# A change to a kernel

A Trainium2 kernel in raw Bass. Each change is traced through the code before it is run; then its result is given, and at the end why.

## The inputs

From the reference program:

~~~python
kernel_name = 'mk_gnn_resnorm_d2_gnn_r16_3ba587'
~~~

The reference program's inputs, by name, type and shape:

~~~text
x: float32 [625, 512]
src: int32 [20625]
dst: int32 [20625]
edge_type_2: int32 [20625]
L0_gnn_W: float32 [512, 512]
L0_gnn_b: float32 [512]
L0_gnn_gamma: float32 [512]
L0_gnn_beta: float32 [512]
L1_gnn_basis1: float32 [30, 512, 512]
L1_gnn_att1: float32 [2, 30]
L1_gnn_gate_w1: float32 [2, 512, 1]
L1_gnn_root1: float32 [512, 512]
L1_gnn_bias1: float32 [512]
L1_gnn_basis2: float32 [30, 512, 512]
L1_gnn_att2: float32 [2, 30]
L1_gnn_gate_w2: float32 [2, 512, 1]
L1_gnn_root2: float32 [512, 512]
L1_gnn_bias2: float32 [512]
~~~

## The kernel

This version passes the check below. Parts that the changes do not touch are left out, as marked.

~~~python
from contextlib import ExitStack
import numpy as np
import concourse.bass as bass
from concourse import mybir
F32 = mybir.dt.float32
F32R = mybir.dt.float32r
F16 = mybir.dt.float16
BF16 = mybir.dt.bfloat16
U16 = mybir.dt.uint16
I32 = mybir.dt.int32
ALU = mybir.AluOpType
ACT = mybir.ActivationFunctionType
AX = mybir.AxisListType
P = 128
N = 625
D = 512
E = 20625
NB = 30
R = 2
PC = 125
NC = N // PC
KC = D // P
N2 = N + 1
HALF = ((0, 320), (320, N2 - 320))
T = -(-E // P)
G = 6
NG = T // G
# ... lines 28 to 30 left out
ROWS = T // 2
MAXW = -(-N // W)
assert T == NG * G and T == 2 * ROWS and G % 2 == 0
KB = 4
PB = NB * KB
CH = 8
SUB = 4
RING = 4
OH = 10
WBLK = 6
EPS = 1e-5
def gnn_block(nc, x, src, dst, etype, W0, b0, gamma, beta,
              basis1, att1, gate1, root1, bias1, basis2, att2, gate2, root2, bias2, out):
    ctx = ExitStack()
    def sem(name):
        return ctx.enter_context(nc.semaphore(name))
    def sb(name, shape, dt, scope=ctx):
        return scope.enter_context(nc.sbuf_tensor(name, shape, dt))
# ... lines 49 to 63 left out
    with ctx:
        reg_r = share([("basis_ring", [P, RING, SUB, D], F32)], [("res", [PC, NC, D], F32)])
        ring, res = reg_r["basis_ring"], reg_r["res"]
# ... lines 67 to 74 left out
        w0_raw, xw, rows_i, BB = (reg_b[n] for n in ("w0_raw", "xw", "rows_i", "BB"))
# ... lines 76 to 78 left out
        B, edgeT, key, key2, base_b, beyond, hlT = (
            reg_x[n] for n in ("B", "edgeT", "key", "key2", "base_b", "beyond", "hlT"))
# ... lines 81 to 87 left out
        xT_full, xT_lo, xT_hi, z, AT, dinv_b, diag, root1_raw, x_sum, root1_lo, root1_hi, zg = (
            reg_z[n] for n in ("xT_full", "xT_lo", "xT_hi", "z", "AT", "dinv_b", "diag", "root1_raw", "x_sum", "root1_lo", "root1_hi", "zg"))
# ... lines 90 to 93 left out
        w0T_full, w0T_lo, w0T_hi, hf, r1T, root2_raw, root2_lo, root2_hi = (
            reg_q[n] for n in ("w0T_full", "w0T_lo", "w0T_hi", "hf", "r1T", "root2_raw", "root2_lo", "root2_hi"))
        xs = sb("xs", [PC, NC, D], F32)
# ... lines 97 to 100 left out
        ident = sb("ident", [P, P], F32)
        ident16 = sb("ident16", [P, P], BF16)
        iota_f = sb("iota_f", [P, 640], F16)
        ones_r = sb("ones_r", [PC, P], F32R)
# ... lines 105 to 113 left out
        S = sb("S", [PB, 2, SUB, 32], F32)
        gw = sb("gw", [P, 2, KC, R], F32)
        gw_hl = sb("gw_hl", [P, 2, KC, 2, R], F32R)
        pair_sum = sb("pair_sum", [2 * R, R], F32)
        vec0 = sb("vec0", [P, 3, KC], F32)
        bias1_q = sb("bias1_q", [P, KC], F32)
        deg = sb("deg", [PC, NC], F32)
        mhalf = sb("mhalf", [P, NC], F32)
        dinv_p = sb("dinv_p", [PC, NC], F32)
        bst = sb("bst", [P, KC, 2, 6], F32)
        bag = sb("bag", [P, KC, 2], F32)
        bn = sb("bn", [P, 4, KC], F32)
# ... lines 126 to 138 stand in the diff
        w_hi, w_lo = sem("w_hi"), sem("w_lo")
        w_moved = [sem(f"w_moved{i}") for i in range(2)]
# ... lines 141 to 145 left out
        main_full = sem("main_full")
        free_act, free_dve = sem("free_act"), sem("free_dve")
        vchain = sem("vchain")
# ... lines 149 to 156 left out
        in_lo, in_hi = sem("in_lo"), sem("in_hi")
        xw_ready = sem("xw_ready")
        at_ready, dinv_ready = sem("at_ready"), sem("dinv_ready")
        z_hi, z_ready = sem("z_hi"), sem("z_ready")
        deg_ready, diag_ready = sem("deg_ready"), sem("diag_ready")
        var_ready, rstd_ready = sem("var_ready"), sem("rstd_ready")
        bn_ready, gelu_done = sem("bn_ready"), sem("gelu_done")
        bb_ready = sem("bb_ready")
        x1_ready = sem("x1_ready")
        t_hi, t_ready = sem("t_hi"), sem("t_ready")
        root_hi, root_ready = sem("root_hi"), sem("root_ready")
# ... lines 168 to 171 left out
        h_sum = sem("h_sum")
        o_ready, out_done = sem("o_ready"), sem("out_done")
        x_pe = {}
        uses, releaser = {}, []
        def use(name, by):
            uses[name] = len(releaser)
            releaser.append(by)
# ... lines 179 to 182 left out
        turned = [("xT", 0)] + [("w0T", k) for k in range(KC)] + [("xT", c) for c in range(1, NC)]
        for name in turned:
            use(name, "act")
        for c in range(NC):
            use(("xw", c), "act")
# ... lines 188 to 206 stand in the diff
            for c in range(NC):
                for r in range(R):
                    use(("Z", L, c, r), "dve")
# ... lines 210 to 217 stand in the diff
        def bank(name):
            return psM[:, uses[name] % 4, :]
        def wait_full(eng, name):
            eng.wait_ge(main_full, uses[name] + 1)
        def release(ins, name, by):
            assert releaser[uses[name]] == by
            ins.then_inc(free_act if by == "act" else free_dve, 1)
        def wait_free(pe, name):
            before = uses[name] - 4
            if before >= 0:
                by = releaser[before]
                pe.wait_ge(free_act if by == "act" else free_dve, releaser[:before + 1].count(by))
        def natural(ap):
            return ap.rearrange("p (k c u) -> p c u k", k=KB, c=KC)
        def in_q(ap):
            return ap.rearrange("p (c u k) -> p c u k", k=KB, c=KC)
        def q_as_natural(ap):
            return ap.rearrange("p (c u k) -> p k c u", k=KB, c=KC)
# ... lines 236 to 243 stand in the diff
            whole = E // (2 * P)
            eng.dma_start(rows_i[0:whole, a], v[0:whole * 2 * P].rearrange("(t h e) -> t h e", h=2, e=P)) \
                .then_inc(edges_in, 16)
            eng.dma_start(rows_i[whole:ROWS, a].rearrange("t h e -> t (h e)")[:, 0:E - whole * 2 * P],
# ... lines 248 to 250 left out
        def _(sp):
# ... lines 252 to 263 left out
            def move(cc):
                L, c = cc // CH, cc % CH
                sp.wait_ge(w_lo, cc + 1)
                if L * KC + c // 2 >= WBLK:
                    sp.wait_ge(main_full, uses[("Z", 0, NC - 1, R - 1)] + 1)
                elif L * KC + c // 2 >= 4:
                    sp.wait_ge(adj_used, T)
                for r in range(R):
                    for j in range(4):
                        sp.dma_start(w_block(L, c // 2)[64 * (c % 2) + 16 * j:64 * (c % 2) + 16 * j + 16, r]
                                     .bitcast(F32),
                                     stage[32 * j + 16 * r:32 * j + 16 * r + 16, cc % 2].bitcast(F32)
                                     ).then_inc(w_moved[cc % 2], 16)
            for n in range(2 * CH * SUB):
                load(n)
                if n % SUB == SUB - 1:
                    if 0 < n // SUB <= FIRST_LATE:
                        move(n // SUB - 1)
                    elif n // SUB > FIRST_LATE + 1:
                        move(n // SUB - 2)
            move(2 * CH - 2)
            move(2 * CH - 1)
            for c in range(NC):
                sp.wait_ge(o_ready, c + 1)
                sp.dma_start(out.rearrange("(c p) o -> p c o", p=PC)[:, c], xs[:, c]).then_inc(out_done, 16)
            sp.wait_ge(out_done, 16 * NC)
        @block.gpsimd
        def _(pool):
            chained = [0]
            def link(ins):
                chained[0] += 1
                ins.then_inc(pchain, 1)
                pool.wait_ge(pchain, chained[0])
# ... lines 297 to 309 left out
            def diff(g):
                n = min(G, T - g * G)
                if g >= 2:
                    pool.wait_ge(win_ready, g - 1)
                nc.gpsimd.tensor_tensor(
                    oh_diff[:, g % 2, 0:n * WIN].rearrange("p (t w) -> p t w", t=n),
                    iota_f[:, 0:WIN].unsqueeze(1).broadcast_to([P, n, WIN]),
                    key[:, g * G:g * G + n].unsqueeze(2).broadcast_to([P, n, WIN]),
                    ALU.subtract).then_inc(diff_ready, 1)
            pool.wait_ge(consts, 6)
# ... lines 320 to 358 stand in the diff
                    .then_inc(root2_in, 16)
# ... lines 360 to 366 stand in the diff
            last = [None]
# ... lines 368 to 371 left out
            def done():
                last[0].then_inc(main_full, 1)
            def basis_part(n):
                cc, g = n // SUB, n % SUB
                if n == 0:
                    pe.wait_ge(ident_in, 2)
                if g == 0 and cc >= 2:
                    pe.wait_ge(w_lo, cc - 1)
                pe.wait_ge(basis_in[n % RING], 16 * (n // RING + 1))
                for j in range(4):
# ... lines 382 to 390 stand in the diff
                wait_free(pe, ("edge", a))
# ... lines 392 to 399 left out
            done()
            pe.wait_ge(base_ready, 1)
# ... lines 402 to 408 stand in the diff
                    if what == "xT":
                        last[0] = nc.tensor.transpose(bank(("xT", c))[:, k * PC:(k + 1) * PC],
# ... lines 411 to 415 left out
            def xw_part(i):
                c, k = i // KC, i % KC
                n = slice(c * PC, (c + 1) * PC)
                pe.wait_ge(in_lo, 2 + k if c == 0 else 1 + KC + c)
                if k == 0:
                    wait_free(pe, ("xw", c))
                mm3(bank(("xw", c))[0:PC, :], xT_hi[:, k, n], xT_lo[:, k, n], w0T_hi[:, k], w0T_lo[:, k],
# ... lines 423 to 430 stand in the diff
                n = min(G, T - g * G)
                for j in range(n):
                    t = g * G + j
                    pe.wait_ge(src_ready, t + 1)
                    for c in range(NC):
                        m = nc.tensor.matmul(psE[0:PC, g % 2, c * WIN:(c + 1) * WIN],
# ... lines 437 to 439 left out
                                             skip_group_check=True)
# ... lines 441 to 450 stand in the diff
                    with pe.Fori(0, T) as t:
                        pe.wait_ge(gen_ready, r * T + t + 1)
                        for c in range(NC):
                            m = nc.tensor.matmul(psE[0:PC, 0, c * WIN:(c + 1) * WIN], oh_src[:, 0, c * PC:(c + 1) * PC],
# ... lines 455 to 467 stand in the diff
                for c in range(c0, c1):
# ... lines 469 to 474 stand in the diff
                    for s in range(NC):
                        pe.wait_ge(z_ready, s + 1)
                        for i in range(2):
                            last[0] = nc.tensor.matmul(bank(("agg0", f, h))[:, 0:n], z[:, i, s, f * P:(f + 1) * P],
# ... lines 479 to 493 stand in the diff
                for f in range(KC):
# ... lines 495 to 525 stand in the diff
                            last[0] = nc.tensor.matmul(bank(("gate_rows", L, h))[0:2 * R, 0:n],
# ... lines 527 to 530 left out
                for b in range(2):
                    pe.wait_ge(w_moved[b], 128 * (CH // 2) * (L + 1))
                for c in range(NC):
                    n = slice(c * PC, (c + 1) * PC)
                    for r in range(R):
# ... lines 536 to 541 left out
                        if (c, r) == (0, 0):
                            pe.wait_ge(gate_rows_ready, 2 * (L + 1))
                            wait_free(pe, ("gate", L))
                            for d in range(NC):
                                last[0] = nc.tensor.matmul(bank(("gate", L))[0:PC, R * d:R * d + R],
# ... lines 547 to 558 stand in the diff
                            pe.wait_ge(zg_ready, R * (d + 1))
                        for r in range(R):
                            at = (d * R + r) * N + a
                            for i in range(2):
                                last[0] = nc.tensor.matmul(bank(("h", f, h))[:, 0:n], zg[:, i, d, r, f * P:(f + 1) * P],
# ... lines 564 to 571 stand in the diff
                if c == 0:
                    pe.wait_ge(root_ready, KC + 1)
# ... lines 574 to 587 left out
        def _(act):
# ... lines 589 to 594 left out
            def link(ins):
                chained[0] += 1
                ins.then_inc(achain, 1)
                act.wait_ge(achain, chained[0])
            def w_part(cc):
                act.wait_ge(basis_used, SUB * (cc + 1))
                if cc >= 2:
                    act.wait_ge(w_moved[cc % 2], 128 * (cc // 2))
                hi, full = stage[:, cc % 2, 0, :], psW[:, cc % 2, :]
                if cc < CH:
                    hi, full = in_q(hi), natural(full)
                nc.scalar.activation(hi, full, ACT.Copy).then_inc(w_hi, 1)
            def window(g):
                n = min(G, T - g * G) * WIN
                act.wait_ge(diff_ready, g + 1)
                link(nc.scalar.activation(oh_diff[:, g % 2, 0:n], oh_diff[:, g % 2, 0:n], ACT.Abs))
                if g >= 2:
                    act.wait_ge(adj_used, G * (g - 1))
                nc.scalar.activation(oh_win[:, g % 2, 0:n], oh_diff[:, g % 2, 0:n], ACT.Relu,
                                     bias=ones_f[:, 0:1], scale=-1.0).then_inc(win_ready, 1)
            def parts(full, hi, ps, name):
                wait_full(act, name)
                nc.scalar.activation(hi, ps, ACT.Copy).then_inc(achain, 1)
# ... lines 618 to 620 left out
                chained[0] += 1
                act.wait_ge(achain, chained[0])
# ... lines 623 to 640 stand in the diff
                    release(nc.scalar.activation(xw[:, c, :], bank(("xw", c))[0:PC, :], ACT.Copy), ("xw", c), "act")
# ... lines 642 to 645 left out
            act.wait_ge(free_act, releaser[:uses[("xw", NC - 1)] + 1].count("act"))
            act.wait_ge(dinv_ready, 1)
# ... lines 648 to 681 stand in the diff
                    ins = nc.scalar.activation(gate_rows[:, a:a + n], bank(("gate_rows", L, h))[0:2 * R, 0:n], ACT.Copy)
                    link(ins)
                    act.sem_inc(free_act, 1)
                    act.sem_inc(gate_rows_ready, 1)
# ... lines 686 to 689 left out
                act.sem_inc(free_act, 1)
                act.sem_inc(gate_ready, 1)
                for c in range(NC):
                    for r in range(R):
# ... lines 694 to 712 stand in the diff
            chained = [0]
            def link(ins):
                chained[0] += 1
                ins.then_inc(vchain, 1)
                dve.wait_ge(vchain, chained[0])
            v = nc.vector
            dve.wait_ge(consts, 4)
            v.tensor_copy(ident16[:], ident[:]).then_inc(ident_in, 1)
# ... lines 721 to 767 left out
            def w_part(cc):
                dve.wait_ge(w_hi, cc + 1)
                lo, full, hi = stage[:, cc % 2, 1, :], psW[:, cc % 2, :], stage[:, cc % 2, 0, :].bitcast(F32)
                if cc < CH:
                    lo, full, hi = in_q(lo), natural(full), in_q(hi)
                v.tensor_tensor(lo, full, hi, ALU.subtract).then_inc(w_lo, 1)
# ... lines 774 to 792 left out
            with dve.If(more > 0):
# ... lines 794 to 797 left out
                with dve.Fori(0, more) as r:
# ... lines 799 to 811 left out
                    with dve.Fori(0, T) as t:
# ... lines 813 to 818 left out
                        to = B[:, :, :, bass.ds(at, W)]
                        dve.wait_ge(gen_used, r * T + t + 1)
# ... lines 821 to 835 stand in the diff
            dve.sem_inc(deg_ready, 1)
            dve.wait_ge(dinv_ready, 1)
# ... lines 838 to 899 stand in the diff
                                      hlT[:, 0, :, n].bitcast(F32), ALU.subtract)
# ... lines 901 to 909 stand in the diff
                    for r in range(R):
                        u = (L * NC + c) * R + r
                        dve.wait_ge(zg_hi, u + 1)
                        link(v.scalar_tensor_tensor(out=zg[:, 1, c, r, :], in0=bank(("Z", L, c, r))[0:PC, :],
                                                    scalar=gate[:, L, c, r:r + 1], in1=zg[:, 0, c, r, :].bitcast(F32),
# ... lines 915 to 940 stand in the diff
            for c in range(NC):
                t = res[:, c, :].rearrange("p (k c u) -> p k c u", k=KB, c=KC)
                link(v.tensor_tensor(t, q_as_natural(xs[:, c, :]),
                                     bias2_b[:].rearrange("p (k c u) -> p k c u", k=KB, c=KC), ALU.add))
                wait_full(dve, ("out", c))
# ... lines 946 to 955 stand in the diff
def kernel(**inputs):
# ... lines 957 to 960 left out
    for name in _INS:
        a = np.ascontiguousarray(inputs[name])
        arrays[f"in_{name}_dram"] = a
        args.append(nc.dram_tensor(f"in_{name}_dram", a.shape, mybir.dt.from_np(a.dtype), kind="ExternalInput").ap())
# ... lines 965 to 968 left out
~~~

## The check

Each version is built for the chip and then run in the instruction-level simulator with its race detector on. The run must end, and the outputs must be finite and agree with the reference within bounds. A version can fail by a data race, a semaphore race, a deadlock, NaN or inf, wrong values, a read of memory that it has not written, or a refusal by the build. The simulator fills memory that was never written with NaN and refuses most reads of bytes that still belong to an earlier tile. The race detector takes semaphore waits and drains, with what follows from them, as order. Queue order serves between TensorE's matmuls and transposes, except in the row-tile case below; on another engine it does not order a compute instruction's write after an earlier compute instruction's read, whatever the distance. It also counts as data races, when nothing orders them, two engines on one PSUM bank and 32-partition quadrant, reads included; two matmuls from different row tiles of one tiling mode into one bank and quadrant; and two Pool instructions in which different Q7 cores both read or both write the same 16 partitions, the cores being counted from each operand's start partition. A wait on an engine's compute instruction covers its earlier compute instructions. Most reads of SBUF or PSUM bytes last written under another tensor's name are refused, padding included.

## Change 1, to the kernel above

~~~diff
--- before.py
+++ after.py
@@ -126,13 +126,14 @@
         lst = sb("lst", [PC, NC, 6], F32)
         lag = sb("lag", [PC, NC, 2], F32)
         lrs = sb("lrs", [PC, NC], F32)
+        lnm = sb("lnm", [PC, 2, NC], F32)
         gate = sb("gate", [PC, 2, NC, R], F32)
         psM = ctx.enter_context(nc.psum_tensor("psM", [P, 4, 512], F32))
         psE = ctx.enter_context(nc.psum_tensor("psE", [P, 2, 512], F32))
         psW = ctx.enter_context(nc.psum_tensor("psW", [P, 2, 512], F32))
         rows_set = sem("rows_set")
         edges_in, att_in = sem("edges_in"), sem("att_in")
-        x_in, w0_in, small_in = sem("x_in"), sem("w0_in"), sem("small_in")
+        x_in, w0_in, small_in, gw_in = sem("x_in"), sem("w0_in"), sem("small_in"), sem("gw_in")
         root1_in, root2_in, bias2_in = sem("root1_in"), sem("root2_in"), sem("bias2_in")
         basis_in = [sem(f"basis_in{i}") for i in range(RING)]
         basis_used = sem("basis_used")
@@ -188,19 +189,24 @@
         use("deg", "dve")
         for h in range(2):
             use(("dinv", h), "dve")
+        NBB = -(-NC * R * NC // 4)
+        BB_STEPS = [[]] + [[b for b in (2 * i, 2 * i + 1) if b < NBB] for i in range(2 * KC - 1)]
+        assert sum(map(len, BB_STEPS)) == NBB
         for f in range(KC):
             for h in range(2):
                 use(("agg0", f, h), "dve")
-        NBB = -(-NC * R * NC // 4)
-        for b in range(NBB):
-            use(("bb", b), "act")
+                for b in BB_STEPS[2 * f + h]:
+                    use(("bb", b), "act")
         for c in range(NC):
             use(("g", c), "dve")
-        for c in range(NC):
+        EARLY = -(-HALF[0][1] // PC)
+        for c in range(EARLY):
             use(("x1T", c), "dve")
-        for f in range(KC):
-            for h in range(2):
+        for h in range(2):
+            for f in range(KC):
                 use(("root1", f, h), "act")
+                if h == 0 and EARLY + f < NC:
+                    use(("x1T", EARLY + f), "dve")
         for L in range(2):
             for h in range(2):
                 use(("gate_rows", L, h), "act")
@@ -210,8 +216,8 @@
                     if (c, r) == (0, 0):
                         use(("gate", L), "act")
             if L == 0:
-                for f in range(KC):
-                    for h in range(2):
+                for h in range(2):
+                    for f in range(KC):
                         use(("h", f, h), "dve")
         for c in range(NC):
             use(("out", c), "dve")
@@ -236,8 +242,8 @@
         def w_block(L, kc):
             b = L * KC + kc
             return w03[:, b % WBLK] if b % WBLK < 4 else w45[:, b % WBLK - 4]
-        FIRST_XW = 2
-        AMONG = (3, 4)
+        FIRST_XW = 3
+        TURN_FIRST = 3
         LEAD = 2
         FIRST_LATE = 2 * (WBLK - KC) + CH
         def edge_rows(eng, a, v):
@@ -320,39 +326,46 @@
             pool.wait_ge(key_ready, 1)
             diff(0)
             diff(1)
-            for i, (what, c) in enumerate(turned):
-                pool.wait_ge(in_hi, i + 1)
-                n = slice(c * PC, (c + 1) * PC)
-                lo, full, hi = (xT_lo[:, :, n], xT_full[:, :, n], xT_hi[:, :, n]) if what == "xT" else \
-                    (w0T_lo[:, c, :], w0T_full[:, c, :], w0T_hi[:, c, :])
-                nc.gpsimd.tensor_tensor(lo, full, hi.bitcast(F32), ALU.subtract).then_inc(in_lo, 1)
-                if i + 2 < NG:
-                    diff(i + 2)
-            for g in range(len(turned) + 2, NG):
-                diff(g)
-            def small(dst_ap, src_ap):
-                pool.dma_start(dst_ap, src_ap, allow_slow_non_contiguous=True).then_inc(small_in, 16)
-            for i, v in enumerate((b0, gamma, beta)):
-                small(vec0[:, i, :], v.rearrange("(c p) -> p c", p=P))
+            def small(dst_ap, src_ap, signal):
+                pool.dma_start(dst_ap, src_ap, allow_slow_non_contiguous=True).then_inc(signal, 16)
+            vectors = [(vec0[:, i, :], v.rearrange("(c p) -> p c", p=P), small_in) for i, v in enumerate((b0, gamma, beta))]
             for kc in range(KC):
-                small(bias1_q[:, kc], bias1.rearrange("(k c u) -> c u k", k=KB, c=KC)[kc])
+                vectors.append((bias1_q[:, kc], bias1.rearrange("(k c u) -> c u k", k=KB, c=KC)[kc], small_in))
             for L, gt in enumerate((gate1, gate2)):
                 for r in range(R):
                     for kc in range(KC):
-                        small(gw[:, L, kc, r], gt[r, :, 0].rearrange("(k c u) -> c u k", k=KB, c=KC)[kc])
+                        vectors.append((gw[:, L, kc, r], gt[r, :, 0].rearrange("(k c u) -> c u k", k=KB, c=KC)[kc],
+                                        gw_in))
+            for g in range(2, NG):
+                i = g - 2
+                if i < len(turned):
+                    what, c = turned[i]
+                    pool.wait_ge(in_hi, i + 1)
+                    n = slice(c * PC, (c + 1) * PC)
+                    lo, full, hi = (xT_lo[:, :, n], xT_full[:, :, n], xT_hi[:, :, n]) if what == "xT" else \
+                        (w0T_lo[:, c, :], w0T_full[:, c, :], w0T_hi[:, c, :])
+                    nc.gpsimd.tensor_tensor(lo, full, hi.bitcast(F32), ALU.subtract).then_inc(in_lo, 1)
+                diff(g)
+                if i >= len(turned) and i - len(turned) < len(vectors):
+                    small(*vectors[i - len(turned)])
             def inverse_root(t, width, by=rstd_ready):
                 nc.gpsimd.tensor_tensor(t, t, mhalf[0:t.shape[0], 0:width], ALU.pow).then_inc(by, 1)
             pool.wait_ge(deg_ready, 1)
             nc.gpsimd.tensor_tensor(dinv_p[:], deg[:], mhalf[0:PC, 0:NC], ALU.pow).then_inc(dinv_ready, 1)
-            pool.wait_ge(main_full, uses[("agg0", KC - 1, 1)] + 1)
-            for kc in range(KC):
-                pool.dma_start(root1_raw[:, kc], root1.rearrange("(k c u) o -> c u k o", k=KB, c=KC)[kc]) \
-                    .then_inc(root1_in, 16)
-            pool.wait_ge(var_ready, 1)
-            inverse_root(bn[:, 2, :], KC)
-            for c in range(NC):
-                pool.wait_ge(var_ready, 2 + c)
-                inverse_root(lrs[:, c:c + 1], 1)
+            for v in vectors[NG - 2 - len(turned):]:
+                small(*v)
+            for f in range(KC):
+                pool.wait_ge(var_ready, f + 1)
+                inverse_root(bn[:, 2, f:f + 1], 1)
+            for c in range(NC):
+                pool.wait_ge(var_ready, KC + 1 + c)
+                link(nc.gpsimd.tensor_tensor(lrs[:, c:c + 1], lrs[:, c:c + 1], mhalf[0:PC, 0:1], ALU.pow))
+                nc.gpsimd.tensor_tensor(lnm[:, 1, c:c + 1], lnm[:, 0, c:c + 1], lrs[:, c:c + 1], ALU.mult) \
+                    .then_inc(rstd_ready, 1)
+            for k in range(KC):
+                pool.wait_ge(root_hi, k + 1)
+                nc.gpsimd.tensor_tensor(in_q(root1_lo[:, k]), natural(root1_raw[:, k]), in_q(root1_hi[:, k].bitcast(F32)),
+                                        ALU.subtract).then_inc(root_ready, 1)
             pool.wait_ge(t_ready, NC + 2 * KC)
             for kc in range(KC):
                 pool.dma_start(root2_raw[:, kc], root2.rearrange("(k c u) o -> c u k o", k=KB, c=KC)[kc]) \
@@ -360,7 +373,7 @@
             pool.wait_ge(gate_ready, 2)
             pool.dma_start(bias2_b[:], bias2.unsqueeze(0).broadcast_to([PC, D])).then_inc(bias2_in, 16)
             for c in range(NC):
-                pool.wait_ge(var_ready, 2 + NC + c)
+                pool.wait_ge(var_ready, KC + NC + 1 + c)
                 inverse_root(lrs[:, c:c + 1], 1)
         @block.tensor
         def _(pe):
@@ -382,9 +395,11 @@
                     m = nc.tensor.matmul(psW[32 * j:32 * j + 32, cc % 2, :], S[:, cc // CH, g, :],
                                          ring[0:PB, n % RING, j, :], start=(g == 0), stop=(g == SUB - 1))
                 m.then_inc(basis_used, 1)
-            def basis(cc):
-                for n in range(cc * SUB, (cc + 1) * SUB):
-                    basis_part(n)
+            parts_done = [0]
+            def basis_upto(n):
+                for i in range(parts_done[0], n + 1):
+                    basis_part(i)
+                parts_done[0] = n + 1
             pe.wait_ge(consts, 4)
             pe.wait_ge(rows_ready, 1)
             for a in range(3):
@@ -402,7 +417,8 @@
             wait_free(pe, "base")
             last[0] = nc.tensor.matmul(bank("base")[:, 0:NG], ones_f[0:1, :], gmm[0:1, 0, :], start=True, stop=True)
             done()
-            for what, c in turned:
+            def turn(i):
+                what, c = turned[i]
                 pe.wait_ge(x_in if what == "xT" else w0_in, 16)
                 wait_free(pe, (what, c))
                 for k in range(KC):
@@ -423,8 +439,12 @@
                     k == 0, k == KC - 1)
                 if k == KC - 1:
                     done()
-            basis(0)
+            for i in range(TURN_FIRST):
+                turn(i)
+            basis_upto(LEAD - 1)
             for g in range(NG):
+                if TURN_FIRST + g < len(turned):
+                    turn(TURN_FIRST + g)
                 pe.wait_ge(win_ready, g + 1)
                 if g >= 2:
                     pe.wait_ge(win_added, g - 1)
@@ -441,10 +461,7 @@
                     m.then_inc(adj_used, 1)
                 if FIRST_XW <= g < FIRST_XW + NC * KC:
                     xw_part(g - FIRST_XW)
-                if g >= LEAD:
-                    basis_part(SUB + g - LEAD)
-            for n in range(SUB + NG - LEAD, 2 * CH * SUB // 2):
-                basis_part(n)
+                basis_upto(LEAD + g)
             more = nc.values_load(more_i[0:1, 0:1], engines=[mybir.EngineType.PE], min_val=0, max_val=N // W)
             with pe.If(more > 0):
                 with pe.Fori(0, more) as r:
@@ -455,13 +472,16 @@
                                                  oh_win[:, 0, 0:WIN], start=(c == 0), stop=(c == NC - 1),
                                                  skip_group_check=True)
                         m.then_inc(gen_used, 1)
-            pe.wait_ge(at_ready, 1)
+            basis_upto(30)
             wait_free(pe, "deg")
-            for c in range(NC):
-                for s in range(NC):
+            for s in range(NC):
+                pe.wait_ge(at_ready, s + 1)
+                for c in range(NC):
                     last[0] = nc.tensor.matmul(bank("deg")[0:PC, 2 * c:2 * c + 2], AT[:, s, c * PC:(c + 1) * PC],
-                                               ones_r[:, 0:2], start=(s == 0), stop=(s == NC - 1))
+                                               ones_r[:, 0:2], start=(s == 0 and c == 0),
+                                               stop=(s == NC - 1 and c == NC - 1), skip_group_check=True)
             done()
+            basis_upto(31)
             pe.wait_ge(diag_ready, 1)
             for h, (c0, c1) in enumerate(((0, 4), (4, NC))):
                 wait_free(pe, ("dinv", h))
@@ -469,6 +489,7 @@
                     last[0] = nc.tensor.matmul(bank(("dinv", h))[:, (c - c0) * PC:(c - c0 + 1) * PC], ones_f[0:PC, :],
                                                diag[:, c, :], start=True, stop=True)
                 done()
+            basis_upto(32)
             for f in range(KC):
                 for h, (a, n) in enumerate(HALF):
                     wait_free(pe, ("agg0", f, h))
@@ -479,15 +500,17 @@
                                                        AT[:, s, a:a + n], start=(s == 0 and i == 0),
                                                        stop=(s == NC - 1 and i == 1))
                     done()
-            for b in range(NBB):
-                wait_free(pe, ("bb", b))
-                o = bank(("bb", b)).bitcast(BF16)
-                for i, q in enumerate(range(4 * b, min(4 * b + 4, NC * R * NC))):
-                    d, t, s = q // (R * NC), q // NC % R, q % NC
-                    last[0] = nc.tensor.transpose(o[0:PC, i * P:i * P + PC],
-                                                  B[:, s, t, d * PC:(d + 1) * PC].bitcast(BF16), ident16[0:PC, 0:PC])
-                done()
-            basis(8)
+                    for b in BB_STEPS[2 * f + h]:
+                        wait_free(pe, ("bb", b))
+                        o = bank(("bb", b)).bitcast(BF16)
+                        for i, q in enumerate(range(4 * b, min(4 * b + 4, NC * R * NC))):
+                            d, t, s = q // (R * NC), q // NC % R, q % NC
+                            last[0] = nc.tensor.transpose(o[0:PC, i * P:i * P + PC],
+                                                          B[:, s, t, d * PC:(d + 1) * PC].bitcast(BF16),
+                                                          ident16[0:PC, 0:PC])
+                        done()
+                basis_upto(33 + f)
+            basis_upto(38)
             for c in range(NC):
                 pe.wait_ge(gelu_done, KC)
                 wait_free(pe, ("g", c))
@@ -495,31 +518,37 @@
                     last[0] = nc.tensor.transpose(bank(("g", c))[0:PC, f * P:(f + 1) * P],
                                                   hf[:, f, c * PC:(c + 1) * PC], ident[:])
                 done()
-            basis(9)
-            for c in range(NC):
+                if c % 2:
+                    basis_upto(39 + c // 2)
+            def x1_turned(c):
                 pe.wait_ge(x1_ready, c + 1)
                 wait_free(pe, ("x1T", c))
                 for k in range(KC):
                     last[0] = nc.tensor.transpose(bank(("x1T", c))[:, k * PC:(k + 1) * PC],
                                                   xs[:, c, k * P:(k + 1) * P], ident[0:PC, 0:PC])
                 done()
+            for c in range(EARLY):
+                basis_upto(41 + c)
+                x1_turned(c)
             pe.wait_ge(root_ready, KC)
-            for f in range(KC):
-                for h, (a, n) in enumerate(HALF):
+            for h, (a, n) in enumerate(HALF):
+                pe.wait_ge(t_ready, (EARLY, NC)[h])
+                for f in range(KC):
                     wait_free(pe, ("root1", f, h))
-                    if (f, h) == (0, 0):
-                        pe.wait_ge(t_ready, NC)
                     for k in range(KC):
                         mm3(bank(("root1", f, h))[:, 0:n], root1_hi[:, k, f * P:(f + 1) * P], root1_lo[:, k, f * P:(f + 1) * P],
                             hlT[:, 0, k, a:a + n], hlT[:, 1, k, a:a + n], k == 0, k == KC - 1)
                     done()
-            basis(10)
+                    if h == 0 and EARLY + f < NC:
+                        x1_turned(EARLY + f)
+                    if f % 2:
+                        basis_upto(44 + 2 * h + f // 2)
             def gates_and_z(L):
-                if L == 1:
-                    pe.wait_ge(t_ready, NC + 2 * KC)
-                else:
+                if L == 0:
                     pe.wait_ge(gw_ready, 1)
                 for h, (a, n) in enumerate(HALF):
+                    if L == 1:
+                        pe.wait_ge(t_ready, NC + (h + 1) * KC)
                     wait_free(pe, ("gate_rows", L, h))
                     for k in range(KC):
                         for i in range(2):
@@ -547,12 +576,11 @@
                                                            gate_rows[:, d * PC:(d + 1) * PC], pair_sum[:],
                                                            start=True, stop=True)
                             done()
-                    if L == 0 and c == 2:
-                        basis(11)
+                    if L == 0:
+                        basis_upto(48 + c)
             gates_and_z(0)
-            basis(12)
-            for f in range(KC):
-                for h, (a, n) in enumerate(HALF):
+            for h, (a, n) in enumerate(HALF):
+                for f in range(KC):
                     wait_free(pe, ("h", f, h))
                     for d in range(NC):
                         if f == 0 and h == 0:
@@ -564,8 +592,7 @@
                                                            BB[:, at:at + n], start=(d + r + i == 0),
                                                            stop=(d == NC - 1 and r + i == 2))
                     done()
-                if f < 3:
-                    basis(13 + f)
+                    basis_upto(min(54 + 2 * (KC * h + f), 2 * CH * SUB - 1))
             gates_and_z(1)
             for c in range(NC):
                 wait_free(pe, ("out", c))
@@ -623,18 +650,23 @@
                 act.sem_inc(free_act, 1)
                 act.sem_inc(in_hi, 1)
             act.wait_ge(consts, 4)
-            for i, (what, c) in enumerate(turned):
+            def turned_parts(i):
+                what, c = turned[i]
                 n = slice(c * PC, (c + 1) * PC)
                 if what == "xT":
                     parts(xT_full[:, :, n], xT_hi[:, :, n],
                           bank(("xT", c))[:, 0:KC * PC].rearrange("p (k n) -> p k n", k=KC), ("xT", c))
                 else:
                     parts(w0T_full[:, c, :], w0T_hi[:, c, :], bank(("w0T", c)), ("w0T", c))
-                if i in AMONG:
-                    window(AMONG.index(i))
+            for i in range(TURN_FIRST):
+                turned_parts(i)
+                if i < 2:
+                    window(i)
             for g in range(NG):
-                if g >= len(AMONG):
+                if g >= 2:
                     window(g)
+                if TURN_FIRST + g < len(turned):
+                    turned_parts(TURN_FIRST + g)
                 if g - FIRST_XW > KC and (g - FIRST_XW) % KC == 1 and (g - FIRST_XW) // KC <= NC:
                     c = (g - FIRST_XW) // KC - 1
                     wait_full(act, ("xw", c))
@@ -648,34 +680,52 @@
             for c in range(NC):
                 nc.scalar.activation(z[:, 0, c, :], xw[:, c, :], ACT.Copy, scale=dinv_p[:, c:c + 1]).then_inc(z_hi, 1)
             act.wait_ge(z_ready, NC)
-            for b in range(NBB):
-                n = min(4, NC * R * NC - 4 * b)
-                wait_full(act, ("bb", b))
-                release(nc.scalar.activation(BB[:, 4 * b * PC:(4 * b + n) * PC].rearrange("p (b n) -> p b n", b=n),
-                                             bank(("bb", b)).bitcast(U16)[0:PC, 0:n * P]
-                                             .rearrange("p (b n) -> p b n", b=n)[:, :, 0:PC], ACT.Copy), ("bb", b), "act")
-            for f in range(KC):
-                act.wait_ge(bn_ready, 1)
-                nc.scalar.activation(hf[:, f, :], hf[:, f, :], ACT.Gelu, bias=bn[:, 1, f:f + 1],
-                                     scale=bn[:, 0, f:f + 1]).then_inc(gelu_done, 1)
-            w_part(8)
+            for f in range(KC + 1):
+                for b in [b for step in BB_STEPS[2 * f:2 * f + 2] for b in step]:
+                    n = min(4, NC * R * NC - 4 * b)
+                    wait_full(act, ("bb", b))
+                    release(nc.scalar.activation(BB[:, 4 * b * PC:(4 * b + n) * PC].rearrange("p (b n) -> p b n", b=n),
+                                                 bank(("bb", b)).bitcast(U16)[0:PC, 0:n * P]
+                                                 .rearrange("p (b n) -> p b n", b=n)[:, :, 0:PC], ACT.Copy),
+                            ("bb", b), "act")
+                if f == KC - 1:
+                    w_part(8)
+                if f == KC:
+                    for kc in range(KC):
+                        act.dma_start(root1_raw[:, kc], root1.rearrange("(k c u) o -> c u k o", k=KB, c=KC)[kc]) \
+                            .then_inc(root1_in, 16)
+                if f:
+                    act.wait_ge(bn_ready, f)
+                    nc.scalar.activation(hf[:, f - 1, :], hf[:, f - 1, :], ACT.Gelu, bias=bn[:, 1, f - 1:f],
+                                         scale=bn[:, 0, f - 1:f]).then_inc(gelu_done, 1)
             act.wait_ge(root1_in, 16 * KC)
             for k in range(KC):
                 nc.scalar.activation(in_q(root1_hi[:, k]), natural(root1_raw[:, k]), ACT.Copy).then_inc(root_hi, 1)
-            w_part(9)
-            for c in range(NC):
+            def x1_hi(c):
                 wait_full(act, ("x1T", c))
                 nc.scalar.activation(hlT[:, 0, :, c * PC:(c + 1) * PC],
                                      bank(("x1T", c))[:, 0:KC * PC].rearrange("p (k n) -> p k n", k=KC),
                                      ACT.Copy).then_inc(t_hi, 1)
-            act.wait_ge(small_in, small_total)
-            for f in range(KC):
-                for h, (a, n) in enumerate(HALF):
+            for c in range(NC):
+                act.wait_ge(rstd_ready, KC + 1 + c)
+                nc.scalar.activation(xs[:, c, :], x_sum[:, c, :], ACT.Identity, bias=lnm[:, 1, c:c + 1],
+                                     scale=lrs[:, c:c + 1]).then_inc(x1_ready, 1)
+                if c == 2:
+                    w_part(9)
+            act.wait_ge(free_act, releaser[:uses[("bb", NBB - 1)] + 1].count("act"))
+            for c in range(EARLY):
+                x1_hi(c)
+            w_part(10)
+            act.wait_ge(small_in, 16 * (3 + KC))
+            for h, (a, n) in enumerate(HALF):
+                for f in range(KC):
                     wait_full(act, ("root1", f, h))
                     n = min(n, N - a)
                     release(nc.scalar.activation(r1T[:, f, a:a + n], bank(("root1", f, h))[:, 0:n], ACT.Identity,
                                                  bias=bias1_q[:, f:f + 1]), ("root1", f, h), "act")
-            w_part(10)
+                    if h == 0 and EARLY + f < NC:
+                        x1_hi(EARLY + f)
+            w_part(11)
             def gates_and_z(L):
                 for h, (a, n) in enumerate(HALF):
                     wait_full(act, ("gate_rows", L, h))
@@ -694,19 +744,19 @@
                         wait_full(act, ("Z", L, c, r))
                         nc.scalar.activation(zg[:, 0, c, r, :], bank(("Z", L, c, r))[0:PC, :], ACT.Copy,
                                              scale=gate[:, L, c, r:r + 1]).then_inc(zg_hi, 1)
-                    if L == 0 and c == 3:
-                        w_part(11)
+                    if L == 1 and c == 1:
+                        act.wait_ge(root2_in, 16 * KC)
+                        nc.scalar.activation(root2_hi[:], root2_raw[:], ACT.Copy).then_inc(root_hi, 1)
             gates_and_z(0)
             w_part(12)
-            for f in range(KC):
-                for h, (a, n) in enumerate(HALF):
-                    n = min(n, N - a)
-                    act.wait_ge(h_sum, 2 * f + h + 1)
+            for h, (a, n) in enumerate(HALF):
+                n = min(n, N - a)
+                for f in range(KC):
+                    i = KC * h + f
+                    act.wait_ge(h_sum, i + 1)
                     nc.scalar.activation(hlT[:, 0, f, a:a + n], r1T[:, f, a:a + n], ACT.Relu).then_inc(t_hi, 1)
-                if f < 3:
-                    w_part(13 + f)
-            act.wait_ge(root2_in, 16 * KC)
-            nc.scalar.activation(root2_hi[:], root2_raw[:], ACT.Copy).then_inc(root_hi, 1)
+                    if i in (1, 3, 5):
+                        w_part(13 + i // 2)
             gates_and_z(1)
         @block.vector
         def _(dve):
@@ -821,15 +871,11 @@
                         v.tensor_tensor(to, to, psE[0:PC, 0, 0:NC * WIN]
                                         .rearrange("p (c t w) -> p c t w", c=NC, t=R), ALU.add).then_inc(gen_added, 1)
                         dve.wait_ge(gen_added, r * T + t + 1)
-            v.tensor_tensor(AT[:], B[:, :, 0, 0:N2], B[:, :, 1, 0:N2], ALU.add).then_inc(vchain, 1)
-            chained[0] += 1
-            dve.wait_ge(vchain, chained[0])
-            for c in range(NC):
+            for c in range(NC):
+                link(v.tensor_tensor(AT[:, c], B[:, c, 0, 0:N2], B[:, c, 1, 0:N2], ALU.add))
                 d = AT[:, c, c * PC:(c + 1) * PC]
-                last = v.tensor_tensor(d, d.bitcast(F32), ident[0:PC, 0:PC], ALU.add)
-            last.then_inc(at_ready, 1)
+                v.tensor_tensor(d, d.bitcast(F32), ident[0:PC, 0:PC], ALU.add).then_inc(at_ready, 1)
             w_part(6)
-            w_part(7)
             wait_full(dve, "deg")
             link(v.tensor_copy(deg[:], bank("deg")[0:PC, 0:2 * NC:2]))
             dve.sem_inc(free_dve, 1)
@@ -838,62 +884,63 @@
             for c in range(NC):
                 last = v.tensor_scalar(diag[:, c, :], ident[0:PC, 0:PC], dinv_p[:, c:c + 1], None, ALU.mult)
             last.then_inc(diag_ready, 1)
+            w_part(7)
+            for c in range(NC):
+                dve.wait_ge(z_hi, c + 1)
+                v.scalar_tensor_tensor(out=z[:, 1, c, :], in0=xw[:, c, :], scalar=dinv_p[:, c:c + 1],
+                                       in1=z[:, 0, c, :].bitcast(F32), op0=ALU.mult, op1=ALU.subtract) \
+                    .then_inc(z_ready, 1)
             for h, (c0, c1) in enumerate(((0, 4), (4, NC))):
                 wait_full(dve, ("dinv", h))
                 release(v.tensor_copy(dinv_b[:, c0 * PC:c1 * PC], bank(("dinv", h))[:, 0:(c1 - c0) * PC]),
                         ("dinv", h), "dve")
-            for c in range(NC):
-                dve.wait_ge(z_hi, c + 1)
-                v.scalar_tensor_tensor(out=z[:, 1, c, :], in0=xw[:, c, :], scalar=dinv_p[:, c:c + 1],
-                                       in1=z[:, 0, c, :].bitcast(F32), op0=ALU.mult, op1=ALU.subtract) \
-                    .then_inc(z_ready, 1)
+            def bn_finish(f):
+                e = slice(f, f + 1)
+                dve.wait_ge(rstd_ready, f + 1)
+                link(v.tensor_tensor(bn[:, 0, e], bn[:, 2, e], vec0[:, 1, e], ALU.mult))
+                link(v.tensor_tensor(bn[:, 3, e], bn[:, 3, e], bn[:, 0, e], ALU.mult))
+                v.tensor_tensor(bn[:, 1, e], bn[:, 3, e], vec0[:, 2, e], ALU.add).then_inc(bn_ready, 1)
             for f in range(KC):
+                e = slice(f, f + 1)
                 for h, (a, n) in enumerate(HALF):
                     n = min(n, N - a)
                     wait_full(dve, ("agg0", f, h))
                     link(v.tensor_tensor(hf[:, f, a:a + n], bank(("agg0", f, h))[:, 0:n], dinv_b[:, a:a + n], ALU.mult))
                     dve.sem_inc(free_dve, 1)
                     last = v.bn_stats(bst[:, f, h, :], hf[:, f, a:a + n])
-            link(last)
-            for f in range(KC):
-                last = v.bn_aggr(bag[:, f, :], bst[:, f].rearrange("p h s -> p (h s)"))
-            link(last)
-            link(v.tensor_scalar(bn[:, 2, :], bag[:, :, 1], EPS, None, ALU.add))
-            dve.sem_inc(var_ready, 1)
-            dve.wait_ge(rstd_ready, 1)
-            dve.wait_ge(small_in, small_total)
-            v.tensor_tensor(bn[:, 0, :], bn[:, 2, :], vec0[:, 1, :], ALU.mult)
-            link(v.tensor_tensor(bn[:, 3, :], bag[:, :, 0], vec0[:, 0, :], ALU.add))
-            link(v.tensor_tensor(bn[:, 3, :], vec0[:, 0, :], bn[:, 3, :], ALU.subtract))
-            link(v.tensor_tensor(bn[:, 3, :], bn[:, 3, :], bn[:, 0, :], ALU.mult))
-            link(v.tensor_tensor(bn[:, 1, :], bn[:, 3, :], vec0[:, 2, :], ALU.add))
-            dve.sem_inc(bn_ready, 1)
+                    if h == 0 and f:
+                        bn_finish(f - 1)
+                link(last)
+                link(v.bn_aggr(bag[:, f, :], bst[:, f].rearrange("p h s -> p (h s)")))
+                v.tensor_scalar(bn[:, 2, e], bag[:, f, 1:2], EPS, None, ALU.add).then_inc(var_ready, 1)
+                if f == 0:
+                    dve.wait_ge(small_in, 16 * (3 + KC))
+                link(v.tensor_tensor(bn[:, 3, e], bag[:, f, 0:1], vec0[:, 0, e], ALU.add))
+                link(v.tensor_tensor(bn[:, 3, e], vec0[:, 0, e], bn[:, 3, e], ALU.subtract))
+            w_part(8)
+            bn_finish(KC - 1)
             def statistics(c, full):
                 link(v.bn_stats(lst[:, c, :], full))
                 link(v.bn_aggr(lag[:, c, :], lst[:, c, :]))
+            def variance(c):
                 v.tensor_scalar(lrs[:, c:c + 1], lag[:, c, 1:2], EPS, None, ALU.add).then_inc(var_ready, 1)
-            def normalise(L, c, full, ready):
-                dve.wait_ge(rstd_ready, 2 + L * NC + c)
+            def normalise(c, full, ready):
+                dve.wait_ge(rstd_ready, KC + NC + 1 + c)
                 v.tensor_scalar(xs[:, c, :], full, lag[:, c, 0:1], lrs[:, c:c + 1], ALU.subtract, ALU.mult) \
                     .then_inc(ready, 1)
-            w_part(8)
             for c in range(NC):
                 wait_full(dve, ("g", c))
                 link(v.scalar_tensor_tensor(out=in_q(x_sum[:, c, :]), in0=natural(xs[:, c, :]), scalar=2.0,
                                             in1=natural(bank(("g", c))[0:PC, :]), op0=ALU.mult, op1=ALU.add))
                 dve.sem_inc(free_dve, 1)
                 statistics(c, x_sum[:, c, :])
-                if c:
-                    normalise(0, c - 1, x_sum[:, c - 1, :], x1_ready)
-            normalise(0, NC - 1, x_sum[:, NC - 1, :], x1_ready)
-            w_part(9)
+                link(v.tensor_scalar(lnm[:, 0, c:c + 1], lag[:, c, 0:1], -1.0, None, ALU.mult))
+                variance(c)
+                if c == 3:
+                    w_part(9)
             dve.wait_ge(free_act, releaser[:uses[("bb", NBB - 1)] + 1].count("act"))
             v.memset(hlT[:, :, :, N:N2].bitcast(F32), 0.0)
-            dve.wait_ge(root_hi, KC)
-            for k in range(KC):
-                v.tensor_tensor(in_q(root1_lo[:, k]), natural(root1_raw[:, k]), in_q(root1_hi[:, k].bitcast(F32)),
-                                ALU.subtract).then_inc(root_ready, 1)
-            for c in range(NC):
+            def x1_lo(c):
                 dve.wait_ge(t_hi, c + 1)
                 n = slice(c * PC, (c + 1) * PC)
                 ins = v.tensor_tensor(hlT[:, 1, :, n], bank(("x1T", c))[:, 0:KC * PC].rearrange("p (k n) -> p k n", k=KC),
@@ -901,9 +948,15 @@
                 link(ins)
                 dve.sem_inc(free_dve, 1)
                 dve.sem_inc(t_ready, 1)
+            for c in range(EARLY):
+                x1_lo(c)
+            w_part(10)
+            for c in range(EARLY, NC):
+                x1_lo(c)
+            dve.wait_ge(gw_in, 16 * 2 * R * KC)
             link(v.tensor_copy(gw_hl[:, :, :, 0], gw[:]))
             v.tensor_tensor(gw_hl[:, :, :, 1], gw[:], gw_hl[:, :, :, 0].bitcast(F32), ALU.subtract).then_inc(gw_ready, 1)
-            w_part(10)
+            w_part(11)
             def z_parts(L):
                 dve.wait_ge(gate_ready, L + 1)
                 for c in range(NC):
@@ -915,26 +968,27 @@
                                                     op0=ALU.mult, op1=ALU.subtract))
                         dve.sem_inc(free_dve, 1)
                         dve.sem_inc(zg_ready, 1)
-                    if L == 0 and c == 3:
-                        w_part(11)
+                    if L == 1 and c == 2:
+                        dve.wait_ge(root_hi, KC + 1)
+                        v.tensor_tensor(root2_lo[:], root2_raw[:], root2_hi[:].bitcast(F32), ALU.subtract) \
+                            .then_inc(root_ready, 1)
             z_parts(0)
             w_part(12)
-            for f in range(KC):
-                for h, (a, n) in enumerate(HALF):
-                    n = min(n, N - a)
+            for h, (a, n) in enumerate(HALF):
+                n = min(n, N - a)
+                for f in range(KC):
+                    i = KC * h + f
                     wait_full(dve, ("h", f, h))
                     t = r1T[:, f, a:a + n]
                     link(v.tensor_tensor(t, t, bank(("h", f, h))[:, 0:n], ALU.add))
                     dve.sem_inc(free_dve, 1)
                     dve.sem_inc(h_sum, 1)
-                    dve.wait_ge(t_hi, NC + 2 * f + h + 1)
+                    dve.wait_ge(t_hi, NC + i + 1)
                     v.scalar_tensor_tensor(out=hlT[:, 1, f, a:a + n], in0=t, scalar=0.0,
                                            in1=hlT[:, 0, f, a:a + n].bitcast(F32), op0=ALU.max, op1=ALU.subtract) \
                         .then_inc(t_ready, 1)
-                if f < 3:
-                    w_part(13 + f)
-            dve.wait_ge(root_hi, KC + 1)
-            v.tensor_tensor(root2_lo[:], root2_raw[:], root2_hi[:].bitcast(F32), ALU.subtract).then_inc(root_ready, 1)
+                    if i in (1, 3, 5):
+                        w_part(13 + i // 2)
             z_parts(1)
             dve.wait_ge(bias2_in, 16)
             dve.wait_ge(basis_used, 2 * CH * SUB)
@@ -946,10 +1000,10 @@
                 link(v.tensor_tensor(res[:, c, :], res[:, c, :], bank(("out", c))[0:PC, :], ALU.add))
                 dve.sem_inc(free_dve, 1)
                 statistics(c, res[:, c, :])
+                variance(c)
                 if c:
-                    normalise(1, c - 1, res[:, c - 1, :], o_ready)
-            normalise(1, NC - 1, res[:, NC - 1, :], o_ready)
-small_total = 16 * (2 * R * KC + 3 + KC)
+                    normalise(c - 1, res[:, c - 1, :], o_ready)
+            normalise(NC - 1, res[:, NC - 1, :], o_ready)
 _INS = ["x", "src", "dst", "edge_type_2", "L0_gnn_W", "L0_gnn_b", "L0_gnn_gamma", "L0_gnn_beta",
         "L1_gnn_basis1", "L1_gnn_att1", "L1_gnn_gate_w1", "L1_gnn_root1", "L1_gnn_bias1",
         "L1_gnn_basis2", "L1_gnn_att2", "L1_gnn_gate_w2", "L1_gnn_root2", "L1_gnn_bias2"]
~~~

### Trace

1. Hunks in the diff's order.
- Declarations: adds `lnm` [PC, 2, NC] and semaphore `gw_in`.
- Uses list: interleaves `bb` with `agg0` and late `x1T` with `root1`; makes `h` the outer loop for `root1` and `("h", f, h)`.
- Constants: `FIRST_XW` 3, `TURN_FIRST` 3.
- Pool: vectors spread over the windows; batch-norm root per `f`; `lnm` product; `root1_lo` moves here; the `root1` load leaves.
- PE: `turn(i)` and `xw_part` inside the window loop; `basis_upto`; `deg` per `s`; `bb` among `agg0`; halves of `root1`, `h` and gates.
- ACT: same interleaving, the `root1` DMA, x1 normalise, `root2_hi` inside `gates_and_z(1)`.
- DVE: per-chunk AT, z before dinv_b, `bn_finish`, `x1_lo`, `root2_lo` in `z_parts(1)`.

2. Early PE order. T = 162, NG = 27, and `turned` has 9 entries. Uses 0 to 3 are edges and base; turns are 4 to 12; `xw` is 13 to 17. Turns 0 to 2 come first and turn 3+g opens trip g. Trip 3 issues turn 6 (use 10), then `xw_part(0)` in use 13, bank 1. Does xw0 complete before turns 7 and 8, breaking `main_full`? Its `done()` comes at k = 3, trip 6; turn 8 is at trip 5. The order of counts holds. Bank 1 was turn 5, released by ACT in trip 2. xw4 starts at g = 19 and needs xw0, which ACT releases at g = 8. The last ACT release is g = 24, below 27.

3. Does Pool lag into a cycle? Trip 6 of PE waits `in_lo` 5. Pool reaches that at g = 6, after `diff(5)`, which waits `win_ready` 4, meaning window 3, which needs `adj_used` 12, meaning PE trip 1. `in_hi` 5 is ACT trip 1. No cycle.

4. Basis schedule. `basis_upto(2+g)` reaches 28 at g = 26, then 30, 31, 32. Previously part 2+g was also issued at trip g, with parts 0 to 3 ahead; only chunk 0 now ends at g = 1, behind window 1, which ACT issues before its loop. Part 31 now follows the `deg` matmuls, which need `at_ready`. DVE raises that before `w_part(6)`, and chunk 6 is finished by part 27, so DVE is not blocked. The place of ACT's `w_part(7)` is in omitted lines; anywhere after the last window and before the z loop, it needs part 31, which needs no ACT z output.

5. Later chunks. Part 36 needs `w_lo` 8, given by DVE `w_part(7)` before z. ACT `w_part(8)` needs part 35, issued at f = 2. Part 40, after g transpose 3, needs `w_lo` 9, which DVE gives before `g` evacuation. `w_part(9)` needs part 39, at c = 1; DVE's copy at c = 3 needs ACT after x1 chunk 2, whose variance DVE has already signalled. Parts 43, 47, 51 precede `w_part` 10, 11, 12. In the h loop i = 1, 3, 5 reach 56, 60, 63; ACT's `w_part(13 + i // 2)` needs 55, 59, 63. Part 60 needs `load(60)`, behind `move(12)`, which needs `w_lo` 13 and Z(0) full. All come earlier.

6. agg0 and bb banks. NBB = 13; the steps are [] and then 0,1 through 12. With deg at u: dinv u+1, u+2; agg00 u+3, agg01 u+4, bb0 u+5, bb1 u+6, agg10 u+7, bb2 u+8, bb3 u+9, agg11 u+10. agg11 waits for bb1, released in ACT's f = 0 trip. ACT's f = 1 trip releases bb2 to bb5 before waiting `bn_ready` 1, which needs agg10 only. agg31 waits for bb9, released at f = 2. ACT and DVE release in the same order as `releaser`.

7. deg. `start=(s == 0 and c == 0)` clears the written-bits over the bank and all four quadrants, since 125 partitions are written. The Trainium skill says a following matmul without the flag overwrites where the bit is clear, so columns 2c begin clean at s = 0 and then accumulate. Per-chunk AT is linked before the diagonal add, and `at_ready` s+1 covers both.

8. Counters. `var_ready` and `rstd_ready`: 4 for batch norm, then 5, then 5. ACT waits KC+1+c = 5 to 9; the final normalise waits 10 to 14. Pool's `lnm` product carries the increment and its power is linked before. `lnm[:, 0, c]` is linked before `variance(c)`. `t_ready` totals 5 + 8 = 13; gate rows of layer 1 wait 9 and 13, matching the columns read. Vectors: 16 go in the loop (i = 9 to 24), 7 after. `small_in` waits 112 for the first seven, `gw_in` 256 for sixteen.

9. root1. Could the ACT load overwrite live z or AT bytes? The old wait was on the last `agg0`; ACT has waited for bb12, which follows agg0(3, 1) on PE, and the Trainium skill says matmuls complete in program order. `root1_hi` waits `root1_in`; Pool's `root1_lo` waits `root_hi` k+1 and touches SBUF only. `root_ready` is raised by Pool four times, then by DVE after ACT's fifth `root_hi`, which lies behind PE's wait for four: ordered.

10. hlT over B. ACT now waits for all `bb` releases before `x1_hi`, and DVE retains its own wait before the memset. Root1 half 0 reads columns 0 to 319, covered by three chunks (375) and `t_ready` 3. Half 1 reads column 625 and waits `t_ready` 5, after the memset on DVE. x1T3 reuses x1T0's bank and r20 reuses r00's; both are released earlier.

11. xs and x_sum. ACT writes xs chunk c after DVE's linked read of it, through `var_ready` and `rstd_ready`. zg bytes are written after PE passed `x1_ready` and `root_ready`, so aliases of x_sum or root1_raw are retired. gelu of f-1 waits `bn_ready` f, which follows that chunk's statistics. Halves of `h` write hlT only after PE's Z(0) reads and after their r1T sums.

12. root2. Pool loads after `t_ready` 13; ACT converts after Z(1, 1), DVE subtracts after Z(1, 2), and PE waits `root_ready` 5 only at the output stage. No circular wait.

13. Forecast: no fault found in the printed lines. The riskiest access is the ACT load into `root1_raw`, closed by `wait_full(act, ("bb", b))` for b = 12. The remaining uncertainty is omitted placement of ACT and DVE basis copies.

Verdict before the run: it passes the check (chance of passing: 80 in 100).

### Result

The version failed with a data race.

~~~text
RaceCondition: Single-core race (core 0)
READ(dinv_b) without proper synchronization with prior op WRITE(dinv_b) which is DVE instruction #259, but this READ is only synchronized with DVE instructions through #258.
Prior Instruction I-4578 : DVE TensorCopy wait:S[main_full]>=21 out=[dt.float32@dinv_b_set:[[626, 128], [1, 500]]] in=[dt.float32@psM_set:[[2048, 128], [1, 500]]]  update:S[free_dve]++1
Current Instruction I-4582 : DVE TensorTensor wait:S[main_full]>=23 out=[dt.float32@hf_set:[[2500, 128], [1, 320]]] in=[dt.float32@psM_set+1024:[[2048, 128], [1, 320]], dt.float32@dinv_b_set:[[626, 128], [1, 320]]] op=AluOpType.mult  update:S[vchain]++1
~~~

## Trying a fix

The message gives the write of `dinv_b`, columns 0 to 499, as DVE #259 and says the multiply for `("agg0", 0, 0)` is synchronised with DVE only through #258. Its wait, `main_full` 23, reaches back through PE to the last `z_ready`. Formerly the `z` loop followed both `dinv_b` copies, so that `z_ready` covered them. The change moves the loop in front, so #258 is the last `z` subtraction and the copies fall outside. Their `free_dve` increments are not awaited by DVE, nor by PE before `("agg0", 0, 0)`. DVE must see both copies complete: the next half also reads columns 500 to 624. Linking each copy supplies this and keeps `z` first. The printed batch-norm, `lnm` and `AT` chains carry their own links or cross-engine waits.

~~~diff
--- before.py
+++ after.py
@@ -893,6 +893,6 @@
             for h, (c0, c1) in enumerate(((0, 4), (4, NC))):
                 wait_full(dve, ("dinv", h))
-                release(v.tensor_copy(dinv_b[:, c0 * PC:c1 * PC], bank(("dinv", h))[:, 0:(c1 - c0) * PC]),
-                        ("dinv", h), "dve")
+                link(v.tensor_copy(dinv_b[:, c0 * PC:c1 * PC], bank(("dinv", h))[:, 0:(c1 - c0) * PC]))
+                dve.sem_inc(free_dve, 1)
             def bn_finish(f):
                 e = slice(f, f + 1)
~~~

Each `dinv_b` copy now increments `vchain` and is awaited before any multiply, so both column ranges are ordered before their first read. `free_dve` still rises once per bank in the same order, as for `deg`, and the copies wait only for PE's `dinv` results, so no cycle arises. The remaining risk is a later fault which this race hid, in the region aliases, the moved `root1` work or left-out basis copies. Chance of passing: 77 in 100.

The patched version passed the check.

The run confirms the fault and its repair: with both `dinv_b` copies linked the check passes, though the patched version was not run on a chip. This cures the race and keeps the `z` loop first. Two links are more order than the check needs. A wait on the second copy covers the first. A link on the first alone would serve as well: the multiply for `("agg0", 0, 0)` reads only columns 0 to 319, and its own `link` covers the second copy before the next half reads columns 500 to 624. No run tested one link alone.

## Why change 1 failed

The rule that decides the case, from the Trainium skill's VectorE page, is that queue order does not make a same-engine read after write safe. Harm on a chip is unclear: that page measured stale reads between consecutive ops and found one intervening DVE op enough. The second copy intervenes here, but those measurements were of other pairs of ops, and this pair was not run on a chip.

The trace in hindsight. Step 1 noted "z before dinv_b", but no later step took it up. Step 6 handled the `dinv` uses only as bank numbers, and step 13 named the ACT load as the riskiest access. The trace never asked whether swapping two DVE blocks keeps their order towards later readers.

Step 2 also miscounts. The message's `main_full` waits put `("dinv", 0)` at use 20 and `("agg0", 0, 0)` at use 22. Five uses therefore precede the turns, not four, so xw0 is use 14 in bank 2. Its predecessor there is still turn 5, so that step's conclusion stands, and the slip does not bear on this fault.

To carry over. When a reorder on one engine moves a write behind the instruction whose semaphore other engines wait on, check what still orders that write before its same-engine reader; an increment that the reader's chain never waits on does not.
